# Attention phase: re-timed schedule of the jobs that share PSUM bank `by`, with the matching prologue and vector-engine step order

A Trainium2 kernel in raw Bass, reviewed for correctness before it was run.

## The reference

~~~python
import numpy as np
import jax
import jax.numpy as jnp
def _softmax(x, axis=-1):
    return jax.nn.softmax(x, axis=axis)
def _gelu(x):
    return jax.nn.gelu(x, approximate=True)
def _silu(x):
    return jax.nn.silu(x)
def _sigmoid(x):
    return jax.nn.sigmoid(x)
def _layernorm(x, axis=-1, eps=1e-5):
    m = jnp.mean(x, axis=axis, keepdims=True)
    v = jnp.var(x, axis=axis, keepdims=True)
    return (x - m) / jnp.sqrt(v + eps)
def _scatter_add(tgt, idx, src, axis=0):
    return tgt.at[idx].add(src)
def _segment_sum(src, seg, n):
    return jax.ops.segment_sum(src, seg, n)
kernel_name = 'mk_conv_preact_d1_conv_nhwc768_04c878'
def setup_inputs(seed: int = 0):
    np.random.seed(seed)
    _w = jnp.asarray
    def _rec_inputs():
        import jax
        import jax.numpy as jnp
        _gk = jax.random.key(seed)
        x = -0.0001538 + 1 * jax.random.normal(jax.random.fold_in(_gk, 1), (8, 32, 32, 768), jnp.float32)
        return x
    x = _rec_inputs()
    def _L0_conv_setup():
        import jax, jax.numpy as jnp
        import numpy as np
        NUM_HEADS = 12
        DIM = 768
        HEAD_DIM = DIM // NUM_HEADS
        SCALE = HEAD_DIM ** (-0.5)
        def _rot_half(t):
            d = t.shape[-1] // 2
            return jnp.concatenate([-t[..., d:], t[..., :d]], axis=-1)
        def _apply_rope_cat(t, rope):
            sin, cos = jnp.split(rope, 2, axis=-1)
            return t * cos + _rot_half(t) * sin
        key = jax.random.key(seed)
        ks = jax.random.split(key, 6)
        B, H, W = (8, 32, 32)
        x = jax.random.normal(ks[0], (B, H, W, DIM), dtype=jnp.float32)
        rope = jax.random.normal(ks[1], (H * W, 2 * HEAD_DIM), dtype=jnp.float32)
        qkv_w = jax.random.normal(ks[2], (DIM, 3 * DIM), dtype=jnp.float32) * DIM ** (-0.5)
        qkv_b = jax.random.normal(ks[3], (3 * DIM,), dtype=jnp.float32) * 0.02
        proj_w = jax.random.normal(ks[4], (DIM, DIM), dtype=jnp.float32) * DIM ** (-0.5)
        proj_b = jax.random.normal(ks[5], (DIM,), dtype=jnp.float32) * 0.02
        return {'x': x, 'rope': rope, 'qkv_w': qkv_w, 'qkv_b': qkv_b, 'proj_w': proj_w, 'proj_b': proj_b}
    _L0_conv_all = _L0_conv_setup()
    _L0_conv_in = {k: v for k, v in _L0_conv_all.items() if k in ('rope', 'qkv_w', 'qkv_b', 'proj_w', 'proj_b', )}
    del _L0_conv_all
    return {
        "x": x,
        "L0_conv_rope": _L0_conv_in["rope"],
        "L0_conv_qkv_w": _L0_conv_in["qkv_w"],
        "L0_conv_qkv_b": _L0_conv_in["qkv_b"],
        "L0_conv_proj_w": _L0_conv_in["proj_w"],
        "L0_conv_proj_b": _L0_conv_in["proj_b"],
    }
def reference(x, L0_conv_rope, L0_conv_qkv_w, L0_conv_qkv_b, L0_conv_proj_w, L0_conv_proj_b):
    import jax
    import jax.numpy as jnp
    def _L0_conv_ref(x, rope, qkv_w, qkv_b, proj_w, proj_b):
        import jax, jax.numpy as jnp
        import numpy as np
        NUM_HEADS = 12
        DIM = 768
        HEAD_DIM = DIM // NUM_HEADS
        SCALE = HEAD_DIM ** (-0.5)
        def _rot_half(t):
            d = t.shape[-1] // 2
            return jnp.concatenate([-t[..., d:], t[..., :d]], axis=-1)
        def _apply_rope_cat(t, rope):
            sin, cos = jnp.split(rope, 2, axis=-1)
            return t * cos + _rot_half(t) * sin
        B, H, W, C = x.shape
        N = H * W
        nh, hd = (NUM_HEADS, HEAD_DIM)
        qkv = jnp.einsum('bnc,cd->bnd', x.reshape(B, N, C), qkv_w) + qkv_b
        qkv = qkv.reshape(B, N, 3, nh, hd).transpose(2, 0, 3, 1, 4)
        q, k, v = (qkv[0], qkv[1], qkv[2])
        q = _apply_rope_cat(q, rope)
        k = _apply_rope_cat(k, rope)
        attn = jnp.einsum('bhqd,bhkd->bhqk', q * SCALE, k)
        attn = jax.nn.softmax(attn, axis=-1)
        out = jnp.einsum('bhqk,bhkd->bhqd', attn, v)
        out = out.transpose(0, 2, 1, 3).reshape(B, H, W, C)
        return jnp.einsum('bhwc,cd->bhwd', out, proj_w) + proj_b
    def _gn(v, G=32, eps=1e-5):
        B_, H_, W_, C_ = v.shape
        g = v.reshape(B_, H_, W_, G, C_ // G)
        m = jnp.mean(g, axis=(1, 2, 4), keepdims=True)
        s = jnp.var(g, axis=(1, 2, 4), keepdims=True)
        return ((g - m) / jnp.sqrt(s + eps)).reshape(v.shape)
    def _ln_c(v, eps=1e-6):
        m = jnp.mean(v, axis=-1, keepdims=True)
        s = jnp.var(v, axis=-1, keepdims=True)
        return (v - m) / jnp.sqrt(s + eps)
    def _ln_t(v, eps=1e-5):
        m = jnp.mean(v, axis=-1, keepdims=True)
        s = jnp.var(v, axis=-1, keepdims=True)
        return (v - m) / jnp.sqrt(s + eps)
    def _to_tokens(v):
        B_, H_, W_, C_ = v.shape
        return v.reshape(B_, H_ * W_, C_)
    def _from_tokens(t, like):
        return t.reshape(like.shape)
    x = x + _L0_conv_ref(_gn(x), L0_conv_rope, L0_conv_qkv_w, L0_conv_qkv_b, L0_conv_proj_w, L0_conv_proj_b)
    return x
_drawn_inputs = setup_inputs
def setup_inputs(seed=0):
    import zlib
    import numpy as np
    out = dict(_drawn_inputs(seed))
    spreads = {}
    factors = {'L0_conv_proj_b': 2.98}
    for name, (base, spread) in spreads.items():
        noise = np.random.default_rng([zlib.crc32(name.encode()), seed]).standard_normal(out[name].shape)
        drawn = base * np.exp(spread * noise) if base else spread * noise
        out[name] = jnp.asarray(drawn.astype(out[name].dtype))
    for name, factor in factors.items():
        out[name] = (out[name] * factor).astype(out[name].dtype)
    return out
~~~

## The kernel before

This version passed the check below.

Parts that the change does not touch are left out, as marked.

~~~python
from contextlib import ExitStack
import concourse.bass as bass
from concourse import mybir
B, N, C, H = 8, 1024, 768, 12
D = C // H
P = 128
CT = C // P
PAIRS = H // 2
GROUP = C // 32
GROUP_P = GROUP // CT
Q = 512
KT = N // P
STEPS = 2 * 2 * (KT // 2)
UNITS = 4
EPS = 1e-5
SCALE = float(D) ** -0.5
WSLOTS = PAIRS + 2
PROD = 3 * CT
MID, PRE, LAST, FINAL = "mid", "pre", "last", "final"
X_JOBS = [("tr", 1), ("q", 0), ("q", 1), ("k", 0), ("k", 1), ("v", 0), ("v", 1), ("tr", 0)]
X_FIRST = 7
V_PLAN = {8: ([("v", 0, 2)], [("v", 0, 3)]), 9: ([("v", 0, 4)], [("v", 0, 4)]), 10: ([("v", 0, 5)], []),
          11: ([("v", 1, 4)], [("v", 1, 3)]), 12: ([("v", 1, 3)], [("v", 1, 3)]),
          13: ([("v", 1, 3)], [("v", 1, 2)])}
MID_PLAN = {0: ([], [("q", 0, 8)]), 1: ([("q", 0, 5)], [("q", 0, 5)]),
            2: ([("q", 1, 5)], [("q", 1, 5)]), 3: ([("q", 1, 4)], [("q", 1, 4)]),
            4: ([("k", 0, 5)], [("k", 0, 5)]), 5: ([("k", 0, 4)], [("k", 0, 4)]),
            6: ([("k", 1, 6)], [("k", 1, 6)]), 7: ([("k", 1, 6)], []),
            **V_PLAN}
LAST_PLAN = {**MID_PLAN, 0: ([], [("q", 0, 6)]), 1: ([("q", 0, 3)], [("q", 0, 3)]),
             2: ([("q", 0, 3)], [("q", 0, 3)]), 3: ([("q", 1, 9)], [("q", 1, 9)])}
X_PLAN = {MID: MID_PLAN, PRE: MID_PLAN, LAST: LAST_PLAN, FINAL: {}}
EVAC_MID = {1: ("q", 0), 3: ("q", 1), 5: ("k", 0), 7: ("k", 1), 10: ("v", 0), 13: ("v", 1)}
EVAC_LAST = {2: ("q", 0), **{s: job for s, job in EVAC_MID.items() if s > 1}}
EVAC = {MID: EVAC_MID, PRE: EVAC_MID, LAST: EVAC_LAST, FINAL: {}}
NORM = {MID: {}, PRE: {14: (0, 1), 15: (2,)}, LAST: {0: (3,), 1: (4,), 2: (5,)}, FINAL: {}}
def mx(head, half, i, nxt=False):
    return [("max", head, half, i, nxt)]
Y_PLAN = {
    0: ([], mx(0, 1, 2), mx(0, 1, 3), []),
    1: (mx(0, 1, 4), mx(0, 1, 5), mx(0, 1, 6), []),
    2: (mx(0, 1, 7), [("row", 0, 1, False)], [], [("sum", -1)]),
    3: (mx(1, 0, 0), mx(1, 0, 1), mx(1, 0, 2), []),
    4: (mx(1, 0, 3), mx(1, 0, 4), mx(1, 0, 5), []),
    5: (mx(1, 0, 6), mx(1, 0, 7), [("row", 1, 0, False)], []),
    6: ([("sum", 0)], [], mx(1, 1, 0), mx(1, 1, 1)),
    7: (mx(1, 1, 2), mx(1, 1, 3), [], []),
    8: (mx(1, 1, 4), mx(1, 1, 5), mx(1, 1, 6), []),
    9: (mx(1, 1, 7), [("row", 1, 1, False)], [], []),
    10: ([], [("sum", 1)], [], []),
    11: ([], [], mx(0, 0, 0, True), []),
    12: (mx(0, 0, 1, True), mx(0, 0, 2, True), mx(0, 0, 3, True), [("sum", 2)]),
    13: (mx(0, 0, 4, True), mx(0, 0, 5, True), mx(0, 0, 6, True), []),
    14: (mx(0, 0, 7, True), [("row", 0, 0, True)], [], []),
    15: (mx(0, 1, 0, True), [], mx(0, 1, 1, True), []),
}
Y_FIRST = 11
def y_plan(kind):
    keep = lambda jobs: [j for j in jobs if kind != FINAL or j[-1] is not True]
    return [tuple(keep(jobs) for jobs in Y_PLAN.get(s, ([], [], [], []))) for s in range(STEPS)]
def y_index(kind):
    order = [j for places in y_plan(kind) for jobs in places for j in jobs]
    return {j: n for n, j in enumerate(order)}
Y_JOBS = len(y_index(MID))
Y_LAST = len(y_index(FINAL))
ROW_0 = y_index(MID)[("row", 0, 0, True)]
POOL_SETUP, DVE_SETUP = 6, 8
def ahead(eng, *values):
    for value in values:
        if not isinstance(value, int):
            eng.to_reg(value)
    return values
def each_iteration(eng, body):
    with eng.Fori(0, B - 1) as b:
        with eng.Fori(0, PAIRS - 2) as p:
            body(b * PAIRS + p, b, p, MID)
        body(b * PAIRS + (PAIRS - 2), b, PAIRS - 2, PRE)
        body(b * PAIRS + (PAIRS - 1), b, PAIRS - 1, LAST)
    with eng.Fori(0, PAIRS - 1) as p:
        body(p + (B - 1) * PAIRS, B - 1, p, MID)
    body(B * PAIRS - 1, B - 1, PAIRS - 1, FINAL)
def phase1(nc, xT, wqkv, bqkv, ropeT, od, rd):
    fp32, f32r = mybir.dt.float32, mybir.dt.float32r
    ALU, ACT, AX = mybir.AluOpType, mybir.ActivationFunctionType, mybir.AxisListType
    x_v = xT.rearrange("b (p t) n -> b t p n", t=CT)
    w_v = wqkv.rearrange("s o (p t) n -> s o p (t n)", t=CT)
    with ExitStack() as ctx:
        def sb(name, shape, dt=fp32):
            return ctx.enter_context(nc.sbuf_tensor(name, shape, dt))
        def ps(name, shape):
            return ctx.enter_context(nc.psum_tensor(name, shape, fp32))
        def sem(name):
            return ctx.enter_context(nc.semaphore(name))
        xn_hi, xn_lo = sb("xn_hi", [P, CT, N], f32r), sb("xn_lo", [P, CT, N], f32r)
        xs = sb("xs", [P, 2, N])
        w_raw = sb("w_raw", [P, CT * P])
        w_hi, w_lo = sb("w_hi", [P, 2, CT * P], f32r), sb("w_lo", [P, 2, CT * P], f32r)
        bias, bias_now = sb("bias", [P, PAIRS, 3]), sb("bias_now", [P, 3])
        sin2, cos2 = sb("sin2", [P, N]), sb("cos2", [P, N])
        raw = {"q": sb("raw_q", [P, N]), "k": sb("raw_k", [P, N]), "v": sb("raw_v", [P, N])}
        rot = sb("rot", [P, N])
        hi = {"q": sb("q_hi", [P, N], f32r), "k": sb("k_hi", [P, N], f32r)}
        lo = {"q": sb("q_lo", [P, N], f32r), "k": sb("k_lo", [P, N], f32r)}
        qa = [sb(f"qa{h}", [P, N], f32r) for h in range(2)]
        qb = [sb(f"qb{h}", [P, N], f32r) for h in range(2)]
        ka = [sb(f"ka{h}", [P, N], f32r) for h in range(2)]
        kb = [sb(f"kb{h}", [P, N], f32r) for h in range(2)]
        vs = [sb(f"vs{h}", [P, KT, 3 * D], f32r) for h in range(2)]
        p_hi, p_lo = sb("p_hi", [P, 4, 2, Q], f32r), sb("p_lo", [P, 2, 2, Q], f32r)
        acc, acc_sum = sb("acc", [P, 2, Q]), sb("acc_sum", [P, Q])
        t1 = sb("t1", [D, Q])
        numer, recip_b = sb("numer", [P, N]), sb("recip_b", [P, N])
        rows = sb("rows", [P, N])
        cols, cols_inv = sb("cols", [P, 2, KT]), sb("cols_inv", [P, KT])
        maxes, neg_m = sb("maxes", [P, 4, 2]), sb("neg_m", [P, 4], f32r)
        ident, ident_r = sb("ident", [P, P]), sb("ident_r", [P, P], f32r)
        ones = sb("ones", [P, P])
        group = sb("group", [P, P])
        stats, mv = sb("stats", [P, 2 * CT, 6]), sb("mv", [P, 2])
        gmean, gdev, gvar, rstd = sb("gmean", [P, 1]), sb("gdev", [P, 2]), sb("gvar", [P, 1]), sb("rstd", [P, 1])
        minus_half = sb("minus_half", [P, 1])
        st = ps("st", [P, 2, 2, Q])
# ... lines 123 to 167 left out
        def y_count(it, n):
            return it * Y_JOBS + Y_FIRST + n + 1
        def w_job(it, o):
            return it * 3 + {"k": 4, "v": 5, "q": 6}[o]
# ... lines 172 to 175 left out
        W_BUF = {"q": 0, "k": 1, "v": 0}
        block = ctx.enter_context(nc.Block())
        @block.sync
        def _(sp):
# ... lines 180 to 247 left out
            def body(it, b, p, kind):
                e = it + 1
                nxt = kind != FINAL
                Y = y_index(kind)
# ... lines 252 to 266 left out
                if kind == PRE:
                    used, nb = ahead(sp, it + (CT + 1), b + 1)
                    sp.wait_ge(xst_done, used)
                    sp.dma_start(xs[:, 0, :], x_v[bass.ds(nb, 1), CT - 1]).then_inc(xst_load, 16)
                sums_to_columns(it, 1, y_taken(it, Y[("sum", -1)]))
                if nxt:
                    load_w(w_job(it, "v"), slot, "v")
# ... lines 274 to 284 left out
                if kind == PRE:
                    load_norm_tile(b + 1, 1, it + (CT + 2))
                    load_norm_tile(b + 1, 0)
                sums_to_columns(it, 0, y_taken(it, Y[("sum", 1)]))
                spread_reciprocals(it, 0)
                if kind == PRE:
# ... lines 291 to 300 left out
        def _(pool):
# ... lines 302 to 329 left out
            def add_up(it, s, Y):
# ... lines 331 to 340 left out
                if r == 3:
                    pool.wait_ge(acc_done, it * 12 + 3 * u + 6)
                    pool.wait_ge(y_done, y_count(it, Y[("sum", u - 1)]))
                    g.tensor_tensor(acc_sum[:], acc[:, 0], acc[:, 1], ALU.add).then_inc(fold_done, 1)
            def normalise(it, h, folds=None):
# ... lines 346 to 364 left out
            def body(it, b, p, kind):
                Y = y_index(kind)
# ... lines 367 to 389 left out
        def _(act):
# ... lines 391 to 396 left out
            def exps(it, s):
                u, r = divmod(s, 4)
                act.wait_ge(st_done, it * STEPS + s + 2)
                act.wait_ge(pv_done, it * STEPS + s + 1)
                act.wait_ge(acc_done, it * 12 + 3 * u + max(r, 1))
                a.activation(p_hi[:, r], st[:, s % 2], ACT.Exp, scale=SCALE).then_inc(hi_done, 1)
                a.activation(st[:, s % 2], st[:, s % 2], ACT.Exp, scale=SCALE).then_inc(exp_done, 1)
            def evacuate(e, count, o, half):
                act.wait_ge(bias_done, e + 1)
                if o != "v" and half == 0 and not (isinstance(e, int) and e == 0):
                    act.wait_ge(qklo_done, e * 2 + ("qk".index(o) - 1))
                act.wait_ge(x_done, count)
                n = "qkv".index(o)
                a.activation(raw[o][:, half * Q:half * Q + Q], bx[:], ACT.Identity,
                             bias=bias_now[:, n:n + 1]).then_inc(x_free, 1)
            def round_qk(e, o):
                n = "qk".index(o)
                act.wait_ge(add_done, e * 2 + n + 1)
                if not (isinstance(e, int) and e == 0):
                    act.wait_ge(set_load[1], e * 96)
                a.copy(hi[o][:], raw[o][:]).then_inc(qkhi_done, 1)
            def v_hi(e, h, count, free):
                act.wait_ge(x_done, count)
                if free is not None:
                    act.wait_ge(pv_done, free)
                a.copy(vs[h][:, :, D:2 * D], bx[:].rearrange("p (t d) -> p t d", d=D)).then_inc(vhi_done, 1)
            def minus_max_row(e, h, half, count):
                act.wait_ge(y_done, count)
                a.copy(qb[h][D:D + 1, half * Q:half * Q + Q], by[D:D + 1, :]).then_inc(y_free, 1)
            def hi_sum_row(it, u, count):
                act.wait_ge(y_done, count)
                if u == 0:
                    act.wait_ge(cols_load, it * 64 + 32)
                elif u == 2:
                    act.wait_ge(cols_load, it * 64 + 64)
                half = u % 2
                a.copy(rows[0:1, half * Q:half * Q + Q], by[0:1, :]).then_inc(y_free, 1)
            def unit_out(it, u):
                act.wait_ge(pv_done, it * STEPS + 4 * u + 8)
                act.wait_ge(u_free, it * 4 + u + 1)
                a.copy(t1[:], u1[D:P, :]).then_inc(t1_done, 1)
                if u == 0:
                    act.wait_ge(cols_load, it * 64 + 32)
                elif u == 2:
                    act.wait_ge(cols_load, it * 64 + 64)
                half = u % 2
                a.copy(rows[D:D + 1, half * Q:half * Q + Q], u2[D:D + 1, :]).then_inc(lorow_done, 1)
            def round_x(b, t):
                act.wait_ge(xnorm_done, b * CT + t + 1)
                a.copy(xn_hi[:, t, :], xs[:, t % 2, :]).then_inc(xhi_done, 1)
            def round_tiles(b, s, kind):
                for t in NORM[kind].get(s, ()):
                    round_x(b + 1, t)
            act.wait_ge(consts_dma, 80)
            act.wait_ge(dve_setup, DVE_SETUP)
            act.wait_ge(pool_setup, POOL_SETUP)
            split_w(0, "q", None)
            for t in range(CT):
                round_x(0, t)
            split_w(1, "k", None)
            evacuate(0, 1, "q", 0)
            evacuate(0, 2, "q", 1)
            split_w(2, "v", 2)
            evacuate(0, 3, "k", 0)
            evacuate(0, 4, "k", 1)
            round_qk(0, "q")
            evacuate(0, 5, "v", 0)
            evacuate(0, 6, "v", 1)
            round_qk(0, "k")
            v_hi(0, 0, 7, None)
            split_w(3, "q", 6)
            minus_max_row(0, 0, 0, Y_FIRST - 2)
            exps(0, 0)
            def body(it, b, p, kind):
                Y, plan = y_index(kind), y_plan(kind)
                nxt = kind != FINAL
                e = it + 1
                for s in range(STEPS):
                    if s == 0:
                        v_hi(it, 1, x_count(it, ("tr", 1)), it * STEPS + 4)
                    if s < STEPS - 1 or nxt:
                        exps(it, s + 1)
                    ended = EVAC[kind].get(s)
                    early = ended and ended not in [job[:2] for job in X_PLAN[kind][s][1]]
                    if early:
                        evacuate(e, x_count(it, ended), *ended)
                    if nxt and s == 7:
                        round_qk(e, "q")
                    if nxt and s == 9:
                        round_qk(e, "k")
                    if kind == LAST:
                        round_tiles(b, s, kind)
                    for j in [j for place in plan[s] for j in place]:
                        if j[0] == "row":
                            minus_max_row(e if j[-1] else it, j[1], j[2], y_count(it, Y[j]))
                        elif j[0] == "sum":
                            hi_sum_row(it, j[1], y_count(it, Y[j]))
                    if kind == PRE:
                        round_tiles(b, s, kind)
                    if s % 4 == 3:
                        unit_out(it, s // 4)
                    if ended and not early:
                        evacuate(e, x_count(it, ended), *ended)
                    if nxt and s == 2:
                        split_w(w_job(it, "k"), "k", it * 8 + 4)
                    if nxt and s == 4:
                        split_w(w_job(it, "v"), "v", x_count(it, ("q", 1)))
                    if nxt and s == 13:
                        split_w(w_job(it, "q"), "q", x_count(it, ("v", 1)))
                    if nxt and s == 14:
                        v_hi(e, 0, x_count(it, ("tr", 0)), it * STEPS + 12)
            each_iteration(act, body)
            hi_sum_row(B * PAIRS, -1, y_count(B * PAIRS - 1, Y_LAST))
        @block.vector
        def _(dve):
            v = nc.vector
            def tile_stats(n, k):
                dve.wait_ge(xst_load, n * 16 + 16)
                v.bn_stats(stats[:, bass.ds(k * 2, 1), :], xs[:, 0, 0:Q])
                v.bn_stats(stats[:, bass.ds(k * 2 + 1, 1), :], xs[:, 0, Q:N]).then_inc(xst_done, 1)
            def partition_stats(b, n):
                dve.wait_ge(xst_done, n)
                v.memset(gdev[:], 0.0)
                v.bn_aggr(mv[:], stats[:].rearrange("p k s -> p (k s)")).then_inc(gn_dve, 1)
            def group_mean(b):
                dve.wait_ge(gn_pe, b * 2 + 1)
                v.tensor_copy(gmean[:], by[:, 0:1]).then_inc(gn_dve, 1)
                dve.wait_ge(gn_dve, b * 5 + 2)
                v.tensor_tensor(gdev[:, 0:1], mv[:, 0:1], gmean[:], ALU.subtract).then_inc(gn_dve, 1)
                dve.wait_ge(gn_dve, b * 5 + 3)
                v.scalar_tensor_tensor(gdev[:, 1:2], gdev[:, 0:1], gdev[:, 0:1], mv[:, 1:2],
                                       ALU.mult, ALU.add).then_inc(gn_dve, 1)
            def group_variance(b):
                dve.wait_ge(gn_pe, b * 2 + 2)
                v.tensor_scalar(gvar[:], by[:, 2:3], EPS, None, ALU.add).then_inc(gn_dve, 1)
            def norm_tile(b, t):
                if t == 0:
# ... lines 534 to 556 left out
                v.tensor_tensor(lo[o][:], raw[o][:], hi[o][:], ALU.subtract).then_inc(qklo_done, 1)
            def v_lo(e, h):
                dve.wait_ge(vhi_done, e * 2 + h + 1)
                v.tensor_tensor(vs[h][:, :, 0:D], bx[:].rearrange("p (t d) -> p t d", d=D),
                                vs[h][:, :, D:2 * D], ALU.subtract).then_inc(x_free, 1)
            def maximum(count, i):
                dve.wait_ge(y_done, count)
                v.tensor_reduce(maxes[:, i // 2, i % 2:i % 2 + 1], by[:], AX.X, ALU.max,
                                negate=True).then_inc(y_free, 1)
                if i == 7:
                    dve.wait_ge(y_free, count + 1)
                    v.tensor_tensor(neg_m[:], maxes[:, :, 0], maxes[:, :, 1], ALU.min).then_inc(negm_done, 1)
            def unit_sum(it, u):
                h, half = divmod(u, 2)
                dve.wait_ge(t1_done, it * 4 + u + 1)
                v.tensor_tensor(t1[:], u1[0:D, :], t1[:], ALU.add).then_inc(t2_done, 1)
                dve.wait_ge(t2_done, it * 4 + u + 1)
                if u == 0:
                    dve.wait_ge(out_done, it * 2 + 1)
                elif u == 2:
                    dve.wait_ge(out_done, it * 2 + 2)
                v.tensor_tensor(numer[h * D:h * D + D, half * Q:half * Q + Q], u2[0:D, :], t1[:],
                                ALU.add).then_inc(u_free, 1)
            def reciprocals(it, h):
                n = it * 2 + (2 if h == 0 else 1)
                dve.wait_ge(cols_load, it * 64 + (64 if h == 0 else 32))
                v.tensor_tensor(cols[:, 0, :], cols[:, 0, :], cols[:, 1, :], ALU.add).then_inc(colsum_done, 1)
                dve.wait_ge(colsum_done, n)
                v.reciprocal(cols_inv[:], cols[:, 0, :]).then_inc(recip_done, 1)
            v.memset(ones[:], 1.0).then_inc(dve_setup, 1)
            for h in range(2):
                v.memset(vs[h][:, :, 2 * D:3 * D].bitcast(fp32), 1.0).then_inc(dve_setup, 1)
                v.memset(kb[h][D:D + 1, :].bitcast(fp32), 1.0).then_inc(dve_setup, 1)
            v.memset(recip_b[0:1, 0:1], 1.0).then_inc(st_done, 1)
            v.memset(recip_b[0:1, 1:2], 1.0).then_inc(lo_done, 2)
            v.memset(recip_b[0:1, 2:3], 1.0).then_inc(pv_done, 4)
            v.memset(recip_b[0:1, 3:4], 1.0).then_inc(y_free, 1)
            v.memset(recip_b[0:1, 4:5], 1.0).then_inc(x_free, 1)
            v.memset(recip_b[0:1, 5:6], 1.0).then_inc(u_free, 1)
            v.memset(recip_b[0:1, 6:7], 1.0).then_inc(lorow_done, 1)
            dve.wait_ge(pool_setup, POOL_SETUP)
            v.tensor_copy(ident_r[:], ident[:]).then_inc(dve_setup, 1)
            dve.wait_ge(consts_dma, 80)
            for h in range(2):
                v.tensor_scalar(sin2[h * D:h * D + 32, :], sin2[h * D:h * D + 32, :], -1.0, None,
                                ALU.mult).then_inc(dve_setup, 1)
            pair_bias(0)
            for t in range(CT):
                tile_stats(t, t)
            partition_stats(0, CT)
            group_mean(0)
            group_variance(0)
            for t in range(CT):
                norm_tile(0, t)
                if t >= 1:
                    x_lo(0, t - 1)
            x_lo(0, CT - 1)
            rope_add(0, "q")
            qk_lo(0, "q")
            rope_add(0, "k")
            qk_lo(0, "k")
            v_lo(0, 0)
            for i in range(8):
                maximum(i + 1, i)
            p_low(0, 0)
            for i in range(2):
                maximum(Y_FIRST - 1 + i, i)
            def body(it, b, p, kind):
                Y, plan = y_index(kind), y_plan(kind)
                nxt = kind != FINAL
                e = it + 1
                def maxima(jobs):
                    for j in jobs:
                        if j[0] == "max":
                            maximum(y_count(it, Y[j]), j[3])
                for s in range(STEPS):
                    if kind == PRE and s == 11:
                        group_mean(b + 1)
                    if kind == PRE and s == 12:
                        group_variance(b + 1)
                    maxima(plan[s][0])
                    if s == 0:
                        v_lo(it, 1)
                    if nxt and s == 9:
                        rope_add(e, "k")
                    maxima(plan[s][1])
                    if s < STEPS - 1 or nxt:
                        p_low(it, s + 1)
                    maxima(plan[s][2] + plan[s][3])
                    if nxt and s == 8:
                        qk_lo(e, "q")
                    if nxt and s == 9:
                        qk_lo(e, "k")
                    if nxt and s == 0:
                        pair_bias(0 if kind == LAST else p + 1)
                    for t in NORM[kind].get(s, ()):
                        norm_tile(b + 1, t)
                    for t in NORM[kind].get(s, ()):
                        x_lo(b + 1, t)
                    if s == 4:
                        reciprocals(it, 1)
                    if kind == MID and s == 10 and not (isinstance(b, int) and b == B - 1):
                        tile_stats(it + CT, p)
                    if kind == PRE and s == 2:
                        tile_stats(it + CT, CT - 2)
                    if kind == PRE and s == 10:
                        tile_stats(it + (CT + 1), CT - 1)
                        partition_stats(b + 1, it + (CT + 2))
                    if s == 13:
                        reciprocals(it, 0)
                    if s % 4 == 3:
                        unit_sum(it, s // 4)
                    if nxt and s == 6:
                        rope_add(e, "q")
                    if nxt and s == 14:
                        v_lo(e, 0)
            each_iteration(dve, body)
            reciprocals(B * PAIRS, 1)
        @block.tensor
        def _(pe):
            t_ = nc.tensor
            def project(e, o, half, first, last, xc, w):
                for i in range(first, last):
                    t, kind = divmod(i, 3)
                    if i == 0:
                        pe.wait_ge(x_free, xc)
                        pe.wait_ge(wlo_done, w + 1)
                    wt, xt = ((w_hi, xn_hi), (w_hi, xn_lo), (w_lo, xn_hi))[kind]
                    m = t_.matmul(bx[:], wt[:, W_BUF[o], t * P:t * P + P], xt[:, t, half * Q:half * Q + Q],
                                  start=i == 0, stop=i == PROD - 1)
                    if i == PROD - 1:
                        m.then_inc(x_done, 1)
            def transpose_v(h, xc):
                pe.wait_ge(x_free, xc)
                part = slice(h * D, h * D + D)
                t_.matmul(bx[:, 0:D], raw["v"][part, 0:P], ident[part, part], start=True, stop=True)
                for t in range(1, KT):
                    m = t_.transpose(bx[:, t * D:t * D + D], raw["v"][part, t * P:t * P + P], ident[part, part])
                m.then_inc(x_done, 1)
            def group_average(b, part, yc=None):
                if yc is not None:
                    pe.wait_ge(y_free, yc)
                pe.wait_ge(gn_dve, b * 5 + (4 if part else 1))
                src, col = (gdev[:, 1:2], 2) if part else (mv[:, 0:1], 0)
                t_.matmul(by[:, col:col + 1], group[:], src, start=True, stop=True).then_inc(gn_pe, 1)
            def scores(it, s):
                h, half, kp = s // 8 % 2, s // 4 % 2, s % 4
                if s % 4 == 0:
                    pe.wait_ge(set_load[h], (it + s // STEPS) * 96 + 96)
                    if s % STEPS == 0:
                        pe.wait_ge(y_free, y_taken(it + s // STEPS - 1, ROW_0))
                    else:
                        pe.wait_ge(y_free, y_taken(it, y_index(MID)[("row", h, half, False)]))
                pe.wait_ge(lo_done, it * STEPS + s + 1)
                for j in range(2):
                    key = slice((2 * kp + j) * P, (2 * kp + j) * P + P)
                    qs = slice(half * Q, half * Q + Q)
                    t_.matmul(st[:, s % 2, j, :], ka[h][:, key], qa[h][:, qs], start=True, stop=False)
                    m = t_.matmul(st[:, s % 2, j, :], kb[h][0:D + 1, key], qb[h][0:D + 1, qs],
                                  start=False, stop=True)
                m.then_inc(st_done, 1)
            def values(it, s):
                u, kp = divmod(s, 4)
                h = u // 2
                if kp == 0:
                    if u == 0:
                        pe.wait_ge(x_free, x_taken(it - 1, ("tr", 0)))
                    elif u == 2:
                        pe.wait_ge(x_free, x_taken(it, ("tr", 1)))
                    pe.wait_ge(u_free, it * 4 + u + 1)
                    pe.wait_ge(lorow_done, it * 4 + u + 1)
                pe.wait_ge(hi_done, it * STEPS + s + 1)
                for j in range(2):
                    t_.matmul(u1[:], vs[h][:, 2 * kp + j, 0:2 * D], p_hi[:, s % 4, j, :],
                              start=kp == 0 and j == 0, stop=kp == 3 and j == 1)
                pe.wait_ge(lo_done, it * STEPS + s + 3)
                for j in range(2):
                    m = t_.matmul(u2[:], vs[h][:, 2 * kp + j, D:3 * D], p_lo[:, s % 2, j, :],
                                  start=kp == 0 and j == 0, stop=kp == 3 and j == 1)
                m.then_inc(pv_done, 1)
            def y_job(it, e, j, count):
                pe.wait_ge(y_free, count)
                if j[0] == "max":
                    _, h, half, i, _ = j
                    if i == 0 and half == 0:
                        pe.wait_ge(set_load[h], e * 96 + 96)
                    qt, kh = half * 4 + i // 2, i % 2
                    m = t_.matmul(by[:], qa[h][:, qt * P:qt * P + P], ka[h][:, kh * Q:kh * Q + Q],
                                  start=True, stop=True)
                elif j[0] == "row":
                    _, h, half, _ = j
                    pe.wait_ge(negm_done, e * 4 + 2 * h + half + 1)
                    for i in range(4):
                        m = t_.matmul(by[:, i * P:i * P + P], neg_m[:, i:i + 1].to_broadcast([P, P]),
                                      ident_r[:], start=True, stop=True)
                else:
                    pe.wait_ge(fold_done, it * 4 + j[1] + 2)
                    m = t_.matmul(by[:], ones[:], acc_sum[:], start=True, stop=True)
                m.then_inc(y_done, 1)
            pe.wait_ge(dve_setup, DVE_SETUP)
            pe.wait_ge(pool_setup, POOL_SETUP)
            group_average(0, 0)
            group_average(0, 1)
            pe.wait_ge(xlo_done, CT)
            for n, (o, half) in enumerate([("q", 0), ("q", 1), ("k", 0), ("k", 1), ("v", 0), ("v", 1)]):
                project(0, o, half, 0, PROD, n + 1, n // 2)
            transpose_v(0, X_FIRST)
            for i in range(8):
                y_job(0, 0, ("max", 0, 0, i, False), i + 1)
            y_job(0, 0, ("row", 0, 0, False), Y_FIRST - 2)
            scores(0, 0)
            for i in range(2):
                y_job(0, 0, ("max", 0, 1, i, False), Y_FIRST - 1 + i)
            def body(it, b, p, kind):
                Y, plan = y_index(kind), y_plan(kind)
                e = it + 1
                done = {}
                def projections(s, part):
                    for o, half, n in X_PLAN[kind].get(s, ([], []))[part]:
                        i = done.get((o, half), 0)
                        w = it * 3 + {"q": 3, "k": 4, "v": 5}[o]
                        done[(o, half)] = i + n
                        while i < done[(o, half)]:
                            m = n
                            if kind == LAST and (o, half) == ("q", 0):
                                pe.wait_ge(xlo_done, b * CT + (CT + i // 3 + 1))
                                m = 3
                            project(e, o, half, i, i + m, x_count(it, (o, half)), w)
                            i += m
                def y_jobs(jobs):
                    for j in jobs:
                        y_job(it, e if j[-1] is True else it, j, y_count(it, Y[j]))
                for s in range(STEPS):
                    if s == 0:
                        transpose_v(1, x_count(it, ("tr", 1)))
                    if s < STEPS - 1 or kind != FINAL:
                        scores(it, s + 1)
                    if kind == PRE and s == 12:
                        pe.wait_ge(gn_dve, (b + 1) * 5 + 5)
                    y_jobs(plan[s][0])
                    projections(s, 0)
                    if kind != FINAL and s == 14:
                        transpose_v(0, x_count(it, ("tr", 0)))
                    y_jobs(plan[s][1])
                    values(it, s)
                    if kind == PRE and s == 11:
                        pe.wait_ge(gn_dve, (b + 1) * 5 + 2)
                    y_jobs(plan[s][2])
                    projections(s, 1)
                    y_jobs(plan[s][3])
                    if kind == PRE and s == 10:
                        group_average(b + 1, 0, y_taken(it, Y[("sum", 1)]))
                    if kind == PRE and s == 11:
                        group_average(b + 1, 1, y_taken(it, Y[("max", 0, 0, 0, True)]))
            each_iteration(pe, body)
            last = B * PAIRS - 1
            y_job(last, last, ("sum", 3), y_count(last, Y_LAST))
def phase2(nc, xT, wp, bp, od, out):
    fp32, f32r = mybir.dt.float32, mybir.dt.float32r
    ALU = mybir.AluOpType
    wp_v = wp.rearrange("(t p) n -> p t n", p=P)
    x_v = xT.rearrange("b (t p) n -> b p t n", p=P)
    out_v = out.rearrange("b (t p) n -> b p t n", p=P)
    od_v = od.rearrange("s p n -> p s n")
    with ExitStack() as ctx:
        def sb(name, shape, dt=fp32):
            return ctx.enter_context(nc.sbuf_tensor(name, shape, dt))
        def sem(name):
            return ctx.enter_context(nc.semaphore(name))
        w_raw = sb("wp_raw", [P, CT, C])
        w_hi, w_lo = sb("wp_hi", [P, CT, C], f32r), sb("wp_lo", [P, CT, C], f32r)
        bias = sb("bias_p", [P, CT])
        att = [sb(f"att{h}", [P, CT, Q]) for h in range(2)]
        att_hi = [sb(f"att_hi{h}", [P, CT, Q], f32r) for h in range(2)]
        att_lo = [sb(f"att_lo{h}", [P, CT, Q], f32r) for h in range(2)]
        res = [sb(f"res{h}", [P, CT, Q]) for h in range(2)]
        banks = [ctx.enter_context(nc.psum_tensor(f"proj{c}", [P, Q], fp32)) for c in range(CT)]
        w_load = [sem(f"wp_load{t}") for t in range(CT)]
# ... lines 835 to 845 left out
        def _(sp):
# ... lines 847 to 860 left out
            def store(b, h):
                b, done = ahead(sp, b, b * 12 + (6 * h + 6))
                sp.wait_ge(out_done, done)
                sp.dma_start(out_v[bass.ds(b, 1), :, :, h * Q:h * Q + Q], res[h][:]).then_inc(out_store[h], 16)
            load(0, 0, True)
            load(0, 1, True)
            with sp.Fori(0, B - 1) as b:
                for h in range(2):
                    store(b, h)
                    load(b + 1, h, False)
            for h in range(2):
                store(B - 1, h)
# ... lines 873 to 875 left out
        def _(act):
# ... lines 877 to 881 left out
            def split(b, h, first):
# ... lines 883 to 885 left out
                nc.scalar.copy(att_hi[h][:], att[h][:]).then_inc(hi_done, 1)
            split(0, 1, True)
            with act.Fori(1, B) as b:
                for h in range(2):
                    split(b, h, False)
        @block.vector
        def _(dve):
# ... lines 893 to 905 left out
            def finish(b, h):
                dve.wait_ge(res_load[h], b * 16 + 16)
                for c in range(CT):
                    dve.wait_ge(proj_done, b * 12 + (6 * h + c + 1))
                    nc.vector.scalar_tensor_tensor(res[h][:, c, :], banks[c][:], bias[:, c:c + 1], res[h][:, c, :],
                                                   ALU.add, ALU.add).then_inc(out_done, 1)
            split(0, 1, True)
            with dve.Fori(0, B - 1) as b:
                for h in range(2):
                    finish(b, h)
                    split(b + 1, h, False)
            for h in range(2):
                finish(B - 1, h)
# ... lines 919 to 946 left out
def build(nc, xT, wqkv, bqkv, ropeT, wp, bp, out):
    fp32 = mybir.dt.float32
    od = nc.dram_tensor("attention_out", [B * PAIRS + 1, P, N], fp32, kind="Internal").ap()
    rd = nc.dram_tensor("reciprocals", [N], fp32, kind="Internal").ap()
    phase1(nc, xT, wqkv, bqkv, ropeT, od, rd)
    phase2(nc, xT, wp, bp, od, out)
def kernel(x, L0_conv_rope, L0_conv_qkv_w, L0_conv_qkv_b, L0_conv_proj_w, L0_conv_proj_b):
# ... lines 954 to 965 left out
    }
    nc = bacc.Bacc("TRN2", target_bir_lowering=False, num_devices=1)
    args = [nc.dram_tensor(n, v.shape, mybir.dt.from_np(v.dtype), kind="ExternalInput").ap()
            for n, v in arrays.items()]
    out = nc.dram_tensor("yT", [B, C, N], mybir.dt.float32, kind="ExternalOutput").ap()
# ... lines 971 to 975 left out
~~~

## The change

The change re-times the row-maximum matmuls over the sixteen steps of a head pair. Each `row` job now starts a step or follows a gap, so it no longer waits on a maximum issued just before it. A third maximum of the next pair's second query half moves ahead of the loop, so `Y_FIRST` becomes 12 and the prologues of all three engines follow. On the vector engine `unit_sum` runs straight after `p_low`, so the accumulators `u1` and `u2` are released earlier for the next unit's `values` matmuls.

~~~diff
--- before.py
+++ after.py
@@ -36,26 +36,26 @@
 NORM = {MID: {}, PRE: {14: (0, 1), 15: (2,)}, LAST: {0: (3,), 1: (4,), 2: (5,)}, FINAL: {}}
 def mx(head, half, i, nxt=False):
     return [("max", head, half, i, nxt)]
 Y_PLAN = {
-    0: ([], mx(0, 1, 2), mx(0, 1, 3), []),
-    1: (mx(0, 1, 4), mx(0, 1, 5), mx(0, 1, 6), []),
-    2: (mx(0, 1, 7), [("row", 0, 1, False)], [], [("sum", -1)]),
-    3: (mx(1, 0, 0), mx(1, 0, 1), mx(1, 0, 2), []),
-    4: (mx(1, 0, 3), mx(1, 0, 4), mx(1, 0, 5), []),
-    5: (mx(1, 0, 6), mx(1, 0, 7), [("row", 1, 0, False)], []),
-    6: ([("sum", 0)], [], mx(1, 1, 0), mx(1, 1, 1)),
-    7: (mx(1, 1, 2), mx(1, 1, 3), [], []),
-    8: (mx(1, 1, 4), mx(1, 1, 5), mx(1, 1, 6), []),
-    9: (mx(1, 1, 7), [("row", 1, 1, False)], [], []),
-    10: ([], [("sum", 1)], [], []),
+    0: ([], mx(0, 1, 3), mx(0, 1, 4), []),
+    1: (mx(0, 1, 5), mx(0, 1, 6), mx(0, 1, 7), []),
+    2: ([], [("row", 0, 1, False)], [], [("sum", -1)]),
+    3: (mx(1, 0, 0), mx(1, 0, 1), [], []),
+    4: (mx(1, 0, 2), mx(1, 0, 3), mx(1, 0, 4), []),
+    5: (mx(1, 0, 5), mx(1, 0, 6), mx(1, 0, 7), []),
+    6: ([("row", 1, 0, False)], [("sum", 0)], mx(1, 1, 0), []),
+    7: (mx(1, 1, 1), mx(1, 1, 2), [], []),
+    8: (mx(1, 1, 3), mx(1, 1, 4), mx(1, 1, 5), []),
+    9: (mx(1, 1, 6), mx(1, 1, 7), [], []),
+    10: ([("row", 1, 1, False)], [], [("sum", 1)], []),
     11: ([], [], mx(0, 0, 0, True), []),
     12: (mx(0, 0, 1, True), mx(0, 0, 2, True), mx(0, 0, 3, True), [("sum", 2)]),
-    13: (mx(0, 0, 4, True), mx(0, 0, 5, True), mx(0, 0, 6, True), []),
-    14: (mx(0, 0, 7, True), [("row", 0, 0, True)], [], []),
-    15: (mx(0, 1, 0, True), [], mx(0, 1, 1, True), []),
+    13: (mx(0, 0, 4, True), mx(0, 0, 5, True), mx(0, 0, 6, True), mx(0, 0, 7, True)),
+    14: ([("row", 0, 0, True)], [], mx(0, 1, 0, True), []),
+    15: (mx(0, 1, 1, True), mx(0, 1, 2, True), [], []),
 }
-Y_FIRST = 11
+Y_FIRST = 12
 def y_plan(kind):
     keep = lambda jobs: [j for j in jobs if kind != FINAL or j[-1] is not True]
     return [tuple(keep(jobs) for jobs in Y_PLAN.get(s, ([], [], [], []))) for s in range(STEPS)]
 def y_index(kind):
@@ -464,9 +464,9 @@
             evacuate(0, 6, "v", 1)
             round_qk(0, "k")
             v_hi(0, 0, 7, None)
             split_w(3, "q", 6)
-            minus_max_row(0, 0, 0, Y_FIRST - 2)
+            minus_max_row(0, 0, 0, Y_FIRST - 3)
             exps(0, 0)
             def body(it, b, p, kind):
                 Y, plan = y_index(kind), y_plan(kind)
                 nxt = kind != FINAL
@@ -618,10 +618,10 @@
             v_lo(0, 0)
             for i in range(8):
                 maximum(i + 1, i)
             p_low(0, 0)
-            for i in range(2):
-                maximum(Y_FIRST - 1 + i, i)
+            for i in range(3):
+                maximum(Y_FIRST - 2 + i, i)
             def body(it, b, p, kind):
                 Y, plan = y_index(kind), y_plan(kind)
                 nxt = kind != FINAL
                 e = it + 1
@@ -641,8 +641,10 @@
                         rope_add(e, "k")
                     maxima(plan[s][1])
                     if s < STEPS - 1 or nxt:
                         p_low(it, s + 1)
+                    if s % 4 == 3:
+                        unit_sum(it, s // 4)
                     maxima(plan[s][2] + plan[s][3])
                     if nxt and s == 8:
                         qk_lo(e, "q")
                     if nxt and s == 9:
@@ -663,10 +665,8 @@
                         tile_stats(it + (CT + 1), CT - 1)
                         partition_stats(b + 1, it + (CT + 2))
                     if s == 13:
                         reciprocals(it, 0)
-                    if s % 4 == 3:
-                        unit_sum(it, s // 4)
                     if nxt and s == 6:
                         rope_add(e, "q")
                     if nxt and s == 14:
                         v_lo(e, 0)
@@ -762,12 +762,12 @@
                 project(0, o, half, 0, PROD, n + 1, n // 2)
             transpose_v(0, X_FIRST)
             for i in range(8):
                 y_job(0, 0, ("max", 0, 0, i, False), i + 1)
-            y_job(0, 0, ("row", 0, 0, False), Y_FIRST - 2)
+            y_job(0, 0, ("row", 0, 0, False), Y_FIRST - 3)
             scores(0, 0)
-            for i in range(2):
-                y_job(0, 0, ("max", 0, 1, i, False), Y_FIRST - 1 + i)
+            for i in range(3):
+                y_job(0, 0, ("max", 0, 1, i, False), Y_FIRST - 2 + i)
             def body(it, b, p, kind):
                 Y, plan = y_index(kind), y_plan(kind)
                 e = it + 1
                 done = {}
~~~

## The check

The check is the build for the chip, then a run in the instruction-level simulator with its race detector on. The run must end, and the outputs must be finite and agree with the reference within bounds. The ways it can end:

A. it passes
B. a data race: two accesses to the same memory (SBUF, PSUM or DRAM) that nothing orders, a PSUM bank conflict among them
C. a semaphore race: a wait that different increments can meet, or an increment or clear that is not ordered with a wait and can change what the wait sees
D. deadlock or hang: instructions wait on each other for ever, whether the build finds the cycle, the simulator stops, or the run times out
E. NaN or inf turns up in an output or on the way
F. wrong values: finite, but they differ from the reference by more than the check allows
G. a read of memory that was never written or still holds another tile's data, or an access out of bounds
H. the build refuses the kernel: no space, an operand or instruction that the hardware rules do not allow, or a check of the builder such as low-precision accumulation
I. the chip stops the program with an error

## The review, before the run

**Job counts for `by`.** The new table holds 2+3+2+2+3+3+3+2+3+2+2+1+4+4+2+2 = 40 jobs, as before. Every (head, half) has maxima 0 to 7 exactly once. The jobs flagged True number 8+1+3 = 12, which equals `Y_FIRST`. FINAL keeps 28 and `Y_LAST` follows.

**Prologue.** Eight maxima take counts 1 to 8. The row takes `Y_FIRST - 3` = 9, and three maxima take `Y_FIRST - 2 + i` = 10 to 12. PE, ACT and DVE agree. The first loop job gets `y_count(0, 0)` = 13.

**Order on `by`.** Each job waits `y_free` for the previous consumer, and each consumer waits `y_done`, so the bank is used serially. Every `row` still directly follows its own maximum 7 in job order, so `maxes` and `neg_m` are not overwritten early.

**Rows before scores.**
- Rows fall at steps 2, 6, 10 and 14.
- `scores(it, s + 1)` needs them at steps 3, 7, 11 and 15, so this is safe.

**Sums.** Sums -1, 0, 1 and 2 fall at steps 2, 6, 10 and 12. The pool's folds wait for the preceding sum in `add_up` with `s` = 3, 7, 11 and 15, which is safe.

**Group-norm use of `by`.** `group_average(b + 1, 0, ...)` still follows sum 1 at step 10. The `gn_dve` waits still guard the jobs at steps 11 and 12.

**Moved `unit_sum`, ordinary trips.** It waits on `t1_done`, which `unit_out` raises after `values(it, s)`. PE issues `values` before places 2 and 3, so a DVE stalled there does not block it. At steps 3 and 7 nothing in the table lies between the old and new positions. At step 11 only the maximum (0,0,0) of the next pair lies between, and `values(it, 11)` does not need it.

**Moved `unit_sum`, kind PRE, step 15.** This place deserves the least trust. `NORM[PRE]` has `15: (2,)`, so input tile 2 of the next batch is normalised in this step.

DVE order is now:
1. `p_low(it, 16)`
2. `unit_sum(it, 3)`
3. `norm_tile(b + 1, 2)`
4. `x_lo(b + 1, 2)`

ACT order is unchanged:
1. `exps(it, 16)`
2. `if kind == PRE: round_tiles(b, s, kind)`, that is `round_x(b + 1, 2)`
3. `unit_out(it, 3)`

With b = 0 and it = 4:
- `unit_sum(4, 3)` waits `t1_done >= 4*4+3+1 = 20`. The twentieth increment comes only from `unit_out(4, 3)`.
- On ACT, `round_x(1, 2)` stands before that and waits `xnorm_done >= 1*6+2+1 = 9`.
- The first batch gives six increments, and tiles 0 and 1 at step 14 give two more, so the count is 8.
- The ninth belongs to `norm_tile(1, 2)`, which sits behind `unit_sum(4, 3)` on DVE.

The body of `norm_tile` is not shown. The prologue pattern of `norm_tile`, `round_x` and `x_lo`, and the per-tile count in `round_x`, make it the producer.

The Trainium skill's "PSUM — Partial Sum Buffer" page says the ScalarE and VectorE queues are strict FIFO. Neither engine can therefore step past its wait. DVE waits for ACT and ACT waits for DVE. PE, the pool and SP then starve.

Before the change `unit_sum` came after the normalisation loops, which broke this cycle. LAST does its tiles at steps 0 to 2, where no `unit_sum` runs, so only PRE is affected. PRE occurs for b = 0 to 6, and the first occurrence is already fatal.

**Earlier failures.** Pair trips 0 to 3 are MID and have no `NORM` work. Buffers, banks, shapes, dtypes and numerics are otherwise unchanged. The omitted SP waits look jobs up by key where they are visible, and the only keys that changed are those of maximum (0,1,2). No race or wrong value shows before trip 4, step 15.

Chances: A 3%, B 1%, C 1%, D 93%, E 0%, F 1%, G 0%, H 1%, I 0%.

Forecast: D

## The result

The version deadlocked.

~~~text
DeadlockException: Deadlock detected!
simulate(): machine quiescent with 8 timeline(s) still parked — deadlock:
  core 0 I-2300: parked on SemWait { wait: SyncWait { sync_type: semaphore, id: 144, ant_name: Some("xnorm_done"), wait_mode: sem_ge_reg, wait_value: None, wait_reg: Some("Activation_tmp_2297") }, receive_overhead_ns: 8 }
  core 0 I-2302: parked on DeviceAcquire { device: Engine { engine: Activation, component: WAIT_STAGE }, role: OTHER, parts: DeviceParts { mask: 65535, mode: 0 } }
  core 0 I-3901: parked on SemWait { wait: SyncWait { sync_type: semaphore, id: 129, ant_name: Some("t1_done"), wait_mode: sem_ge_reg, wait_value: None, wait_reg: Some("DVE_tmp_3898") }, receive_overhead_ns: 7 }
  core 0 I-3903: parked on DeviceAcquire { device: Engine { engine: DVE, component: WAIT_STAGE }, role: OTHER, parts: DeviceParts { mask: 65535, mode: 0 } }
  core 0 I-3905: parked on DeviceAcquire { device: Engine { engine: DVE, component: WAIT_STAGE }, role: OTHER, parts: DeviceParts { mask: 65535, mode: 0 } }
  core 0 I-468: parked on SemWait { wait: SyncWait { sync_type: semaphore, id: 146, ant_name: Some("xlo_done"), wait_mode: sem_ge_reg, wait_value: None, wait_reg: Some("SP_tmp_465") }, receive_overhead_ns: 0 }
  core 0 I-6142: parked on SemWait { wait: SyncWait { sync_type: semaphore, id: 131, ant_name: Some("u_free"), wait_mode: sem_ge_reg, wait_value: None, wait_reg: Some("PE_tmp_6057") }, receive_overhead_ns: 12 }
  core 0 I-8496: parked on SemWait { wait: SyncWait { sync_type: semaphore, id: 104, ant_name: Some("hi_done"), wait_mode: sem_ge_reg, wait_value: None, wait_reg: Some("Pool_tmp_1173") }, receive_overhead_ns: 8 }
  Core 0: DVE waits for ACT, ACT waits for DVE.
  The program has branches, so an instruction said to be still to come may never run.
  Core 0: DVE is stuck at I-3901 (TensorTensor, kernel.py:572): t1_done (Sem129) is 19 and must be >= 20. ACT I-1759 (TensorCopy, kernel.py:437) adds 1 on each pass of its loop, and ACT is stuck in that loop at I-2300; 19 more instructions would add to it.
  Core 0: ACT is stuck at I-2300 (TensorCopy, kernel.py:446): xnorm_done (Sem144) is 8 and must be >= 9. DVE I-3870 (TensorScalarPtr, kernel.py:536) adds 1 on each pass of its loop, and DVE is stuck in that loop at I-3901; 5 more instructions would add to it.
  Core 0: PE is stuck at I-6142 (EventSemaphore, just before kernel.py:730): u_free (Sem131) is 20 and must be >= 21. DVE I-3278 (TensorTensor, kernel.py:578) adds 1 on each pass of its loop, and DVE is stuck in that loop at I-3901; 19 more instructions would add to it.
[cut]
~~~

## The repair

A later version passed the same check. Against the failing version:

~~~diff
--- before.py
+++ after.py
@@ -485,22 +485,22 @@
                     if nxt and s == 9:
                         round_qk(e, "k")
                     if kind == LAST:
                         round_tiles(b, s, kind)
                     for j in [j for place in plan[s] for j in place]:
                         if j[0] == "row":
                             minus_max_row(e if j[-1] else it, j[1], j[2], y_count(it, Y[j]))
                         elif j[0] == "sum":
                             hi_sum_row(it, j[1], y_count(it, Y[j]))
+                    if s % 4 == 3:
+                        unit_out(it, s // 4)
                     if kind == PRE:
                         round_tiles(b, s, kind)
-                    if s % 4 == 3:
-                        unit_out(it, s // 4)
                     if ended and not early:
                         evacuate(e, x_count(it, ended), *ended)
                     if nxt and s == 2:
                         split_w(w_job(it, "k"), "k", it * 8 + 4)
                     if nxt and s == 4:
                         split_w(w_job(it, "v"), "v", x_count(it, ("q", 1)))
                     if nxt and s == 13:
                         split_w(w_job(it, "q"), "q", x_count(it, ("v", 1)))
                     if nxt and s == 14:
~~~

## Why

The cause is the move of two lines in the vector engine's step. `if s % 4 == 3: unit_sum(it, s // 4)` now stands directly after `p_low(it, s + 1)`, ahead of the two `NORM` loops. Before the change it stood behind them. The scalar engine's step kept its order, with `round_tiles(b, s, kind)` ahead of `unit_out(it, s // 4)` when the kind is PRE.

The two orders meet only where one step has both a `NORM` tile and `s % 4 == 3`. `PRE: {14: (0, 1), 15: (2,)}` makes that step 15 of a PRE trip, for tile 2. The first PRE trip has b = 0 and it = `PAIRS - 2` = 4.

In code order, for that step:
- DVE: `unit_sum(4, 3)` comes first, `norm_tile(1, 2)` after it.
- ACT: `round_x(1, 2)` comes first, `unit_out(4, 3)` after it.

So on each engine the waiter stands ahead of the increment that the other engine needs. `unit_sum(4, 3)` waits for `it * 4 + u + 1` = 20 on `t1_done`. Trips 0 to 3 gave 16, and units 0 to 2 of trip 4 gave 3, which is the 19 in the message. The twentieth belongs to `unit_out(4, 3)`.

`round_x(1, 2)` waits for `b * CT + t + 1` = 6 + 2 + 1 = 9 on `xnorm_done`. Six increments came from the first batch and two from tiles 0 and 1 at step 14, which is the 8 in the message. The ninth comes from DVE behind `unit_sum(4, 3)`. The tool states the cycle as "DVE waits for ACT, ACT waits for DVE."

PE is a victim. `u_free` holds one increment from the set-up `memset` and 19 from `unit_sum`, so 20. The 21 it wants is `it * 4 + u + 1` with it = 5 and u = 0. PE had therefore passed `values(4, 15)` and stopped at the next trip's first `values`. SP and Pool are also parked, on `xlo_done` and `hi_done`.

The repair moves `unit_out` above `if kind == PRE: round_tiles(b, s, kind)`. ACT now runs `unit_out(4, 3)` first. It needs `pv_done` >= 4*16 + 4*3 + 8 = 84, which is the 4 from set-up plus 80 `values` steps, the last being `values(4, 15)`. It also needs `u_free` >= 20, which was reached. Neither depends on `norm_tile(1, 2)`. Then `t1_done` reaches 20, DVE passes `unit_sum(4, 3)` and normalises tile 2, and `round_x(1, 2)` follows.

This cures the fault, because both engines now do the unit before the tile. No wait was weakened and no count was altered. The original kernel also agreed with itself, with the tile first on both sides. The swap has no other effect, since only PRE at step 15 has both calls.

The new `Y_PLAN`, `Y_FIRST = 12` and the changed prologues have nothing to do with the deadlock. The repair leaves them all in place and the later version passed. Returning `unit_sum` to its old place under the new table should also break the cycle (not run).

All but the first line of the body of `norm_tile` is left out of the listing. The tool names the `xnorm_done` producer as a DVE instruction at kernel.py:536, which fits that function. Exactly which SP line waits on `xlo_done` is not settled, nor whether it is the tile load or another wait.

## On a chip

A chip would very probably hang as well. The Trainium skill's "PSUM — Partial Sum Buffer" page gives ScalarE and VectorE strict FIFO queues, so neither could step past its wait, and "Debugging Trainium Hangs" lists unsatisfiable semaphore waits among the causes of kernel hangs. This rests on those pages and the wait counts in the code; no chip run is shown.

## The review in hindsight

The review was right, down to the trip, the step and the semaphore values it gave: 20 wanted on `t1_done`, and 9 wanted against 8 reached on `xnorm_done`. The deciding step was to write out both engines' order for PRE at step 15 and not for a typical step: "`round_x(1, 2)` stands before that and waits `xnorm_done >= 1*6+2+1 = 9`", set against `unit_sum(4, 3)` now standing ahead of `norm_tile(1, 2)`.

It reached that step by asking which work the moved call had jumped over, and then looking in `NORM` for a step that has both. Steps 3, 7 and 11 were checked and dismissed for stated reasons.

The producer of `xnorm_done` had to be inferred, because nearly all of the body of `norm_tile` is left out. The review said so, and the tool's line for kernel.py:536 agrees. No real flaw shows in the argument.

## What to carry to other kernels

When a call that waits on another engine moves within an in-order step, list every call it jumped over and ask whether the other engine needs one of them before it reaches the awaited increment. If two engines exchange two pairs of signals in one step, both must handle the pairs in a compatible order. Check the special trip kinds as well as the common one: here only the step that had both a normalisation tile and a unit end could close the cycle.
